# A change to a kernel

A Trainium2 kernel in Tile for eight cores. Each change is traced through the code before it is run; then its result is given, and at the end why.

## The inputs

From the reference program:

~~~python
kernel_name = 'mk_conv_seq_d2_conv_nhwc256_c2f12c'
~~~

The reference program's inputs, by name, type and shape, before any split over the cores:

~~~text
x: bfloat16 [4, 64, 64, 256]
L0_conv_Wf: bfloat16 [256, 32]
L0_conv_bf: bfloat16 [32]
L0_conv_Wg: bfloat16 [256, 32]
L0_conv_bg: bfloat16 [32]
L0_conv_Wh: bfloat16 [256, 128]
L0_conv_bh: bfloat16 [128]
L0_conv_Wo: bfloat16 [128, 256]
L0_conv_bo: bfloat16 [256]
L1_conv_Wq: bfloat16 [256, 256]
L1_conv_Wk: bfloat16 [256, 256]
L1_conv_Wv1: bfloat16 [256, 256]
L1_conv_Wv2: bfloat16 [256, 256]
L1_conv_Wo: bfloat16 [256, 256]
L1_conv_ln_agg_g: bfloat16 [256]
L1_conv_ln_agg_b: bfloat16 [256]
L1_conv_W1: bfloat16 [256, 512]
L1_conv_b1: bfloat16 [512]
L1_conv_W2: bfloat16 [512, 256]
L1_conv_b2: bfloat16 [256]
L1_conv_ln_out_g: bfloat16 [256]
L1_conv_ln_out_b: bfloat16 [256]
~~~

## The kernel

This version passes the check below.

~~~python
import numpy as np
from concourse import bass, mybir
from concourse.libnrt import PhysicalAddress, get_dma_mask_from_physical, logical_to_physical_core_id
from concourse.kernels.custom_comms.operand import DstId, remote_transfer
BF = mybir.dt.bfloat16
F32 = mybir.dt.float32
ALU = mybir.AluOpType
ACTF = mybir.ActivationFunctionType
POOL = mybir.EngineType.Pool
SP = mybir.EngineType.SP
PEE = mybir.EngineType.PE
ACTE = mybir.EngineType.Activation
DVEE = mybir.EngineType.DVE
def input_shard_spec():
    return {"x": (("core_a", "core_b"), None, None, None)}
def _xfer(dst_phys, mask, sem, src, dst):
    pa = PhysicalAddress.from_phys(dst_phys)
    return remote_transfer(
        dst_ids=[DstId(rid=pa.rid, pnc=pa.pnc)], dma_engine_mask=mask, remote_sem=sem.sem, src=src, dst=dst
    )
def _exchange(tc, cc, sem, pairs):
    per = 16 // len(pairs)
    for arm in tc.SwitchCoreId([POOL], n=128):
        me = arm.pa.phys
        free = get_dma_mask_from_physical(me, me ^ 1)
        eng = [e for e in range(16) if free >> e & 1]
        ts = []
        for k, (src, dst) in enumerate(pairs):
            mask = sum(1 << e for e in eng[k * per:(k + 1) * per])
            ts.append(_xfer(me ^ 1, mask, sem, src, dst))
        cc.remote_dma_fused(ts)
    return per * len(pairs)
def _gather_out(tc, cc, sem, src, dst_of_rank, store, acquire):
    for arm in tc.SwitchCoreId([POOL, SP], n=512):
        me = arm.pa.phys
        r = arm.logical % 8
        if r == 0:
            cc.wait_inc(sem, 7 * 8, acquire=acquire)
            store()
            continue
        root = logical_to_physical_core_id(arm.logical - r, arm.node_id_4, trn_type="TRN2")
        free = get_dma_mask_from_physical(me, root)
        eng = [e for e in range(16) if free >> e & 1][:8]
        cc.remote_dma_fused([_xfer(root, sum(1 << e for e in eng), sem, src, dst_of_rank(r))])
RLO, RHI = 2.0 ** -100, 2.0 ** 80
def kernel(tc, ins, outs):
    nc = tc.nc
    out = outs[0]
    hs = [nc.sync.partition_id() % 2, nc.scalar.partition_id() % 2]
    identd = nc.inline_tensor(np.eye(128, dtype=np.float32), name="identd")
    with tc.sbuf_pool(name="flag", bufs=1) as fp:
        flag = fp.tile([128, 8, 16], BF, name="flag")
        bad = fp.tile([128, 1], F32, name="bad")
        _layers(tc, ins, out, hs, identd, flag, bad)
        redo = nc.values_load(bad[0:1, 0:1].bitcast(mybir.dt.int32))
        with tc.If(redo != 0):
            _layers(tc, ins, out, hs, identd, None, None)
def _layers(tc, ins, out, hs, identd, flag, bad):
    nc = tc.nc
    V, S, G, T = nc.vector, nc.scalar, nc.gpsimd, nc.tensor
    safe = flag is None
    NP = 8
    stage = [nc.dram_tensor(f"stage{t}{'s' if safe else ''}", [256, 2, 4, 256], BF) for t in range(NP)]
    from contextlib import ExitStack
    st = ExitStack()
    wp = st.enter_context(tc.sbuf_pool(name="w", bufs=1))
    bigp = st.enter_context(tc.sbuf_pool(name="big", bufs=1))
    sc = ExitStack()
    scp = sc.enter_context(tc.sbuf_pool(name="sc", bufs=1))
    l0 = ExitStack()
    lp = l0.enter_context(tc.sbuf_pool(name="l0", bufs=1, side="right"))
    pp = l0.enter_context(tc.sbuf_pool(name="pp", bufs=4, side="right"))
    xlp = l0.enter_context(tc.sbuf_pool(name="xl", bufs=1, side="right"))
    x = ins["x"]
    xsb = [xlp.tile([128, 16, 256], BF, name=f"xsb{rh}") for rh in range(2)]
    def load_x(rh, t0, t1):
        for ch in range(2):
            eng, h = ((nc.sync, hs[0]), (nc.scalar, hs[1]))[ch]
            o = (h * 32, 32 - h * 32)
            src = x[0, bass.ds(o[rh], 32), bass.ds(o[ch], 32), :].rearrange("(t r) c d -> r c t d", r=2)
            for r in range(2):
                p0 = r * 64 + ch * 32
                eng.dma_start(out=xsb[rh][p0:p0 + 32, t0:t1, :], in_=src[r][:, t0:t1, :])
    load_x(0, 0, 16)
    load_x(1, 0, 16)
    def load(name, shape, src, dt=BF, eng=None):
        early = name in ("identf", "wf1", "wg1", "bfr", "bgr", "wh", "wo0", "bh", "bo", "wq", "wk", "wv1", "wo1", "w2")
        t = (scp if early else wp).tile(shape, dt, name=name)
        (eng or nc.gpsimd).dma_start(out=t[:], in_=src)
        return t
    def w3(k):
        return ins[k][:, :].rearrange("(a p) d -> p a d", p=128)
    def col(k):
        return ins[k][:].rearrange("(a p) -> p a", p=128)
    def row(k):
        return ins[k][:].rearrange("(o d) -> o d", o=1)
    identf = load("identf", [128, 128], identd[:, :], dt=F32)
    wf1 = load("wf1", [128, 2, 32], w3("L0_conv_Wf"))
    wg1 = load("wg1", [128, 2, 32], w3("L0_conv_Wg"))
    bfr = load("bfr", [1, 32], row("L0_conv_bf"))
    bgr = load("bgr", [1, 32], row("L0_conv_bg"))
    wh = load("wh", [128, 2, 128], w3("L0_conv_Wh"))
    wo0 = load("wo0", [128, 256], ins["L0_conv_Wo"][:, :])
    bh = load("bh", [128, 1], ins["L0_conv_bh"][:].rearrange("(d o) -> d o", o=1))
    bo = load("bo", [128, 2], col("L0_conv_bo"))
    wq = load("wq", [128, 2, 256], w3("L1_conv_Wq"))
    wk = load("wk", [128, 2, 256], w3("L1_conv_Wk"))
    wv1 = load("wv1", [128, 2, 256], w3("L1_conv_Wv1"))
    wv2 = load("wv2", [128, 2, 256], w3("L1_conv_Wv2"))
    wo1 = load("wo1", [128, 2, 256], w3("L1_conv_Wo"))
    w1 = load("w1", [128, 2, 512], w3("L1_conv_W1"))
    w2 = load("w2", [128, 4, 256], w3("L1_conv_W2"))
    b1 = load("b1", [128, 4], col("L1_conv_b1"))
    g1 = load("g1", [128, 2], col("L1_conv_ln_agg_g"))
    bb1 = load("bb1", [128, 2], col("L1_conv_ln_agg_b"))
    b2c = load("b2c", [128, 2], col("L1_conv_b2"))
    g2b = load("g2b", [128, 256], row("L1_conv_ln_out_g").to_broadcast([128, 256]))
    b2b = load("b2b", [128, 256], row("L1_conv_ln_out_b").to_broadcast([128, 256]))
    ms = ExitStack()
    ms.enter_context(tc.manual_schedule(engines={PEE, ACTE, DVEE, POOL}))
    ident = wp.tile([128, 128], BF, name="ident")
    V.tensor_copy(ident[:], identf[:])
    wf = scp.tile([128, 2, 4, 32], BF, name="wf")
    wg = scp.tile([128, 2, 4, 32], BF, name="wg")
    V.tensor_copy(wf[:], wf1[:].unsqueeze(2).to_broadcast([128, 2, 4, 32]))
    V.tensor_copy(wg[:], wg1[:].unsqueeze(2).to_broadcast([128, 2, 4, 32]))
    bff = wp.tile([128, 1], F32, name="bff")
    bgf = wp.tile([128, 1], F32, name="bgf")
    bgq = wp.tile([128, 1], F32, name="bgq")
    ones_row = wp.tile([1, 128], BF, name="ones_row")
    V.memset(ones_row[:], 1.0)
    epst = wp.tile([128, 1], F32, name="epst")
    G.memset(epst[:], 1e-5)
    b1f = wp.tile([128, 4], F32, name="b1f")
    bop = wp.tile([128, 2], F32, name="bop")
    idc = wp.tile([128, 2, 256], BF, name="idc")
    wo1c = wp.tile([128, 2, 256], BF, name="wo1c")
    w2c = wp.tile([128, 4, 256], BF, name="w2c")
    def setup_idc():
        V.memset(idc[:], -1.0 / 256.0)
        for a in range(2):
            V.tensor_scalar_add(out=idc[:, a, a * 128:(a + 1) * 128], in0=identf[:], scalar1=-1.0 / 256.0)
    def setup_g():
        V.tensor_copy(g1f[:], g1[:])
        V.tensor_add(out=hb[:], in0=bb1[:], in1=b2c[:])
    def centre(src, dst, n, sm):
        def f1():
            V.reduce_sum(out=sm[:], in_=src[:], axis=mybir.AxisListType.X)
            V.tensor_scalar_mul(out=sm[:], in0=sm[:], scalar1=1.0 / 256.0)
        def f2():
            for k in range(n):
                V.tensor_scalar_sub(out=dst[:, k, :], in0=src[:, k, :], scalar1=sm[:, k:k + 1])
        return [f1, f2]
    g1f = wp.tile([128, 2], F32, name="g1f")
    hb = wp.tile([128, 2], F32, name="hb")
    sm2 = wp.tile([128, 2], F32, name="sm2")
    sm4 = wp.tile([128, 4], F32, name="sm4")
    setup_parts = [setup_idc, setup_g] + centre(wo1, wo1c, 2, sm2) + centre(w2, w2c, 4, sm4)
    Xo = [scp.tile([128, 2, 8, 64], BF, name=f"Xo{q}") for q in range(4)]
    Xt = [scp.tile([128, 2, 8, 64], BF, name=f"Xt{q}") for q in range(4)]
    Xc = bigp.tile([128, 2, 32, 2, 64], BF, name="Xc")
    Xco = bigp.tile([128, 2, 32, 2, 32], BF, name="Xco")
    qT = scp.tile([128, 2, 32, 64], BF, name="qT")
    kT = scp.tile([128, 2, 64, 64], BF, name="kT")
    Bt = bigp.tile([128, 32, 256], BF, name="Bt")
    cc = st.enter_context(
        tc.collective(
            replica_groups=[list(range(8))],
            shared_outs=[t[:] for t in Xt] + [r[:, :, :, :] for r in stage] + ([] if safe else [flag[:]]),
            sems=4 + NP + 1,
        )
    )
    xT = lp.tile([128, 2, 4096], BF, name="xT")
    Fr = lp.tile([128, 4096], BF, name="Fr")
    Gr = lp.tile([128, 2048], BF, name="Gr")
    Vt = lp.tile([128, 32, 130], BF, name="Vt")
    V.memset(Vt[:, :, 128:130], 1.0)
    QB = scp.tile([128, 2, 64, 4, 32], BF, name="QB")
    G.memset(QB[:], 0.0)
    def late_bias():
        ptmp = xtile()
        for a in range(2):
            T.matmul(ptmp[:, a:a + 1], lhsT=wo0[:, a * 128:(a + 1) * 128], rhs=bh[:], start=True, stop=True)
        V.tensor_add(out=bop[:], in0=ptmp[:, 0:2], in1=bo[:])
        ptmp2 = xtile()
        for f in range(4):
            for a in range(2):
                T.matmul(ptmp2[:, f:f + 1], lhsT=w1[:, a, f * 128:(f + 1) * 128], rhs=b2c[:, a:a + 1], start=a == 0, stop=a == 1)
        V.tensor_sub(out=b1f[:], in0=b1[:], in1=ptmp2[:, 0:4])
    def unit(u):
        c0 = u * 512
        def tr():
            pt = xtile(BF, 1024)
            for a in range(2):
                for k in range(4):
                    t = u * 4 + k
                    T.transpose(pt[:, a * 512 + k * 128:a * 512 + (k + 1) * 128], xsb[t // 16][:, t % 16, a * 128:(a + 1) * 128], ident[:])
            pv = pt[:].rearrange("p (a c) -> p a c", a=2)
            if u < 2:
                V.tensor_copy(xT[:, 0, c0:c0 + 512], pv[:, 0])
                S.copy(xT[:, 1, c0:c0 + 512], pv[:, 1])
            else:
                V.tensor_copy(xT[:, :, c0:c0 + 512], pv)
        def fg(w, dst):
            def f():
                pf = xtile()
                for a in range(2):
                    T.matmul(pf[:], lhsT=w[:, a].rearrange("p r d -> p (r d)"), rhs=xT[:, a, c0:c0 + 512], start=a == 0, stop=a == 1)
                if u < 2 and dst is Gr:
                    S.activation(dst[:, c0:c0 + 512], pf[:], ACTF.Identity, bias=bgq[:], scale=0.25)
                elif dst is Fr:
                    V.tensor_scalar_add(out=dst[:, c0:c0 + 512], in0=pf[:], scalar1=bff[:])
                else:
                    V.tensor_scalar(out=dst[:, c0:c0 + 512], in0=pf[:], scalar1=bgf[:], scalar2=0.25, op0=ALU.add, op1=ALU.mult)
            return f
        def v():
            pv = xtile()
            for k in range(4):
                d = c0 + k * 128
                for a in range(2):
                    T.matmul(pv[:, k * 128:(k + 1) * 128], lhsT=xT[:, a, d:d + 128], rhs=wh[:, a, :], start=a == 0, stop=a == 1)
            (S.copy if u < 2 else V.tensor_copy)(Vt[:, u * 4:u * 4 + 4, 0:128], pv[:].rearrange("p (k v) -> p k v", k=4))
        gs = [fg(wg, Gr)] if u < 4 else []
        return [tr, fg(wf, Fr)] + gs + [v]
    psX = l0.enter_context(tc.psum_pool(name="psX", bufs=2))
    psS = l0.enter_context(tc.psum_pool(name="psS", bufs=2))
    psO = l0.enter_context(tc.psum_pool(name="psO", bufs=1))
    def xtile(dt=F32, n=512):
        return psX.tile([128, n], dt, name="xb")
    def proj_qk(w, dst, q, g):
        def f():
            pq = xtile()
            for a in range(2):
                T.matmul(pq[:], lhsT=w[:, a, g * 128:(g + 1) * 128], rhs=Xo[q][:, a].rearrange("p r c -> p (r c)"), start=a == 0, stop=a == 1)
            V.tensor_copy(dst[:, g, q * 8:q * 8 + 8, :].rearrange("p r c -> p (r c)"), pq[:])
        return f
    def spread_q(q, g):
        def f():
            for hh in range(4):
                sl = slice(32 * hh, 32 * hh + 32)
                cp = G.tensor_copy
                if q == 3:
                    cp = (S.copy, S.copy, V.tensor_copy, G.tensor_copy)[hh]
                cp(QB[sl, g, :, hh, q * 8:q * 8 + 8], qT[sl, g, q * 8:q * 8 + 8, :].rearrange("p i l -> p l i"))
        return f
    def proj_b(q, m):
        def f():
            pb = xtile()
            for j in range(2):
                for a in range(2):
                    r = m * 4 + j * 2
                    T.matmul(pb[:, j * 256:(j + 1) * 256], lhsT=Xo[q][:, a, r:r + 2, :].rearrange("p r c -> p (r c)"), rhs=wv1[:, a, :], start=a == 0, stop=a == 1)
            r0 = q * 8 + m * 4
            for k in range(2):
                for rep in range(2):
                    (S.copy if q == 3 else V.tensor_copy)(Bt[64 * rep:64 * rep + 64, r0 + k:r0 + k + 3:2, :], pb[64 * k:64 * k + 64, :].rearrange("p (j d) -> p j d", j=2))
        return f
    def proj_k_other(q, g):
        def f():
            pk = xtile()
            r0 = 32 + q * 8
            for a in range(2):
                T.matmul(pk[:], lhsT=wk[:, a, g * 128:(g + 1) * 128], rhs=Xc[:, a, :, :, r0:r0 + 8].rearrange("p j s r -> p r s j"), start=a == 0, stop=a == 1)
            V.tensor_copy(kT[:, g, r0:r0 + 8, :].rearrange("p r c -> p (r c)"), pk[:])
        return f
    def relayout_other(qt):
        for s in range(2):
            for a in range(2):
                V.tensor_copy(Xc[:, a, :, s, 32 + qt * 8:32 + qt * 8 + 8].rearrange("p j r -> p r j"), Xt[qt][:, a, :, (1 - s) * 32:(1 - s) * 32 + 32])
    def relayout_own(dst, q, a, eng):
        eng(dst[:, a, :, :, q * 8:q * 8 + 8].rearrange("p j s r -> p r s j"), Xo[q][:, a].rearrange("p r (s j) -> p r s j", s=2))
    groups = []
    for qt in range(4):
        k = 0
        while k < 32:
            nk = 2
            groups.append((qt, list(range(k, k + nk))))
            k += nk
    stiles = {}
    def emit_S(n):
        qt, gk = groups[n]
        s = psS.tile([128, 2, 512], F32, name="s")
        for i, kt in enumerate(gk):
            T.matmul(s[:, i, :], lhsT=Fr[:, kt * 128:(kt + 1) * 128], rhs=Gr[:, qt * 512:(qt + 1) * 512], start=True, stop=not safe)
            if safe:
                T.matmul(s[:, i, :], lhsT=ones_row[:], rhs=mrow[:, qt * 512:(qt + 1) * 512], start=False, stop=True)
        stiles[n] = s
    ons, onTs = {}, {}
    def normalise_q(qt, o):
        rD = lp.tile([128, 2, 2, 1], F32, name="rD", bufs=2)
        o4 = o[:, :, 0:258].rearrange("p b (c v) -> p b c v", c=2)
        V.reciprocal(rD[:], o4[:, :, :, 128:129])
        if not safe:
            V.tensor_copy(rall[:, qt * 4:qt * 4 + 4], rD[:].rearrange("p b c o -> p (b c o)"))
        on = lp.tile([128, 2, 2, 128], BF, name="on", bufs=2)
        V.tensor_mul(out=on[:], in0=o4[:, :, :, 0:128], in1=rD[:].to_broadcast([128, 2, 2, 128]))
        ons[qt] = on
    def finish_q(qt):
        q0 = qt * 512
        def f1():
            pt = xtile(BF, 512)
            for c in range(4):
                T.transpose(pt[:, c * 128:(c + 1) * 128], ons[qt][:, c // 2, c % 2, :], ident[:])
            onT = lp.tile([128, 512], BF, name="onT", bufs=2)
            V.tensor_copy(onT[:], pt[:])
            onTs[qt] = onT
        def f2(a):
            def f():
                y = xtile()
                T.matmul(y[:], lhsT=wo0[:, a * 128:(a + 1) * 128], rhs=onTs[qt][:], start=True, stop=True)
                V.scalar_tensor_tensor(out=Xo[qt][:, a].rearrange("p r c -> p (r c)"), in0=y[:], scalar=bop[:, a:a + 1], in1=xT[:, a, q0:q0 + 512], op0=ALU.add, op1=ALU.add)
            return f
        def f3():
            n = _exchange(tc, cc, cc.sems[qt], [(Xo[qt][:], Xt[qt][:])])
            cc.wait_inc(cc.sems[qt], n, acquire=[Xt[qt][:]])
            for a in range(2):
                if qt == 3:
                    relayout_own(Xc, qt, a, S.copy)
                else:
                    relayout_own(Xc, qt, a, G.tensor_copy)
                    relayout_own(Xco, qt, a, G.tensor_copy)
        chain = [[f1], [f2(0)], [f2(1), f3]]
        chain += [[proj_qk(wq, qT, qt, g)] for g in range(2)]
        chain += [[proj_qk(wk, kT, qt, g)] for g in range(2)]
        for g in range(2):
            chain[3 + g].append(spread_q(qt, g))
        bs = [proj_b(qt, m) for m in range(2)]
        return chain, bs
    def other_q(qt):
        return [[lambda: relayout_other(qt)]] + [[proj_k_other(qt, g)] for g in range(2)]
    rall = None if safe else bigp.tile([128, 16], F32, name="rall")
    sched = {}
    mrow = lp.tile([1, 2048], BF, name="mrow") if safe else None
    def row_max():
        for c in range(16):
            mx = lp.tile([128, 8], F32, name="mx", bufs=2)
            for k in range(4):
                s = psS.tile([128, 2, 512], F32, name="s")
                for i in range(2):
                    kb = k * 2 + i
                    T.matmul(s[:, i, :], lhsT=Gr[:, c * 128:(c + 1) * 128], rhs=Fr[:, kb * 512:(kb + 1) * 512], start=True, stop=True)
                V.reduce_max(out=mx[:, k * 2:k * 2 + 2], in_=s[:], axis=mybir.AxisListType.X)
            m1 = lp.tile([128, 1], F32, name="m1", bufs=2)
            V.reduce_max(out=m1[:], in_=mx[:], axis=mybir.AxisListType.X)
            mb = lp.tile([128, 1], BF, name="mb", bufs=2)
            V.tensor_scalar_mul(out=mb[:], in0=m1[:], scalar1=-1.0)
            pm = xtile()
            T.matmul(pm[0:1, 0:128], lhsT=mb[:], rhs=ident[:], start=True, stop=True)
            V.tensor_copy(mrow[:, c * 128:(c + 1) * 128], pm[0:1, 0:128])
    def at(n, fs):
        sched.setdefault(n, []).extend(fs)
    for u in range(2, 0 if safe else 8):
        us = unit(u)
        n0 = (u - 2) * 2
        at(n0, us[:1])
        at(n0 + 1, us[1:])
    at(13, [late_bias])
    for k, f in enumerate(setup_parts):
        at((28, 29, 44, 45, 46, 47)[k], [f])
    for qt in range(3):
        chain, bs = finish_q(qt)
        n0 = 16 * (qt + 1)
        for k, c in enumerate(chain):
            at(n0 + 1 + k, c)
        for k, b in enumerate(bs):
            at(n0 + 9 + k, [b])
        if qt > 0:
            oth = other_q(qt - 1)
            at(n0 + 6, oth[0])
            for k, c in enumerate(oth[1:]):
                at(n0 + 11 + k, c)
    def early_bias():
        pb = xtile()
        for k, r in enumerate((bfr, bgr)):
            rr = scp.tile([1, 4, 32], BF, name=f"brr{k}")
            V.tensor_copy(rr[:], r[:].unsqueeze(1).to_broadcast([1, 4, 32]))
            T.matmul(pb[:, k:k + 1], lhsT=rr[:].rearrange("p a b -> p (a b)"), rhs=ones_row[:, 0:1], start=True, stop=True)
        V.tensor_copy(bff[:], pb[:, 0:1])
        V.tensor_copy(bgf[:], pb[:, 1:2])
        V.tensor_scalar_mul(out=bgq[:], in0=bgf[:], scalar1=0.25)
    u0, u1 = unit(0), unit(1)
    u0[0]()
    early_bias()
    u0[1]()
    u0[2]()
    if safe:
        for f in [u0[3]] + u1 + [f for u in range(2, 8) for f in unit(u)]:
            f()
        row_max()
        emit_S(0)
        emit_S(1)
    else:
        emit_S(0)
        emit_S(1)
        for f in (u1[0], u0[3], u1[1], u1[2]):
            f()
        sched[0].insert(0, u1[3])
    for n, (qt, gk) in enumerate(groups):
        p = pp.tile([128, 2, 512], BF, name="p")
        S.activation(p[:], stiles.pop(n)[:], ACTF.Exp)
        if n + 2 < len(groups):
            emit_S(n + 2)
        if gk[0] == 0:
            o = psO.tile([128, 2, 512], F32, name="o")
        for i, kt in enumerate(gk):
            for c in range(4):
                T.matmul(o[:, c // 2, (c % 2) * 129:(c % 2) * 129 + 129], lhsT=p[:, i, c * 128:(c + 1) * 128], rhs=Vt[:, kt, 0:129], start=kt == 0 and c % 2 == 0, stop=kt == 31 and c % 2 == 1)
        if gk[-1] == 31:
            normalise_q(qt, o)
        for f in sched.get(n, []):
            f()
    chain, last_b = finish_q(3)
    oth = other_q(2)
    oth[0][0]()
    order = [chain[0], oth[1], chain[1], oth[2], chain[2], chain[3], chain[4], chain[5], chain[6]]
    for c in order:
        for f in c:
            f()
    l0.close()
    mp = st.enter_context(tc.sbuf_pool(name="l1", bufs=1, side="right"))
    yp = st.enter_context(tc.sbuf_pool(name="y", bufs=4, side="right"))
    ps2 = st.enter_context(tc.psum_pool(name="ps2", bufs=2))
    ps1 = st.enter_context(tc.psum_pool(name="ps1", bufs=2))
    psH = st.enter_context(tc.psum_pool(name="psH", bufs=1))
    Ct = mp.tile([128, 32, 256], BF, name="Ct")
    E = mp.tile([128, 2, 2, 64, 32], BF, name="E")
    EBs = [mp.tile([128, 2, 2, 2, 128], BF, name=f"EB{k}") for k in range(3)]
    for eb in EBs:
        G.memset(eb[:], 0.0)
    def one(dt=F32, n=512):
        return ps1.tile([128, n], dt, name="one")
    def proj_b_last(m):
        pb = one()
        for j in range(2):
            for a in range(2):
                r = m * 4 + j * 2
                T.matmul(pb[:, j * 256:(j + 1) * 256], lhsT=Xo[3][:, a, r:r + 2, :].rearrange("p r c -> p (r c)"), rhs=wv1[:, a, :], start=a == 0, stop=a == 1)
        for k in range(2):
            for rep in range(2):
                S.copy(Bt[64 * rep:64 * rep + 64, 24 + m * 4 + k:24 + m * 4 + k + 3:2, :], pb[64 * k:64 * k + 64, :].rearrange("p (j d) -> p j d", j=2))
    def proj_k_last(g):
        pk = one()
        for a in range(2):
            T.matmul(pk[:], lhsT=wk[:, a, g * 128:(g + 1) * 128], rhs=Xc[:, a, :, :, 56:64].rearrange("p j s r -> p r s j"), start=a == 0, stop=a == 1)
        S.copy(kT[:, g, 56:64, :].rearrange("p r c -> p (r c)"), pk[:])
    def proj_c(m, eng):
        pc = one()
        for k in range(2):
            j2 = m * 2 + k
            for a in range(2):
                T.matmul(pc[:, k * 256:(k + 1) * 256], lhsT=Xc[:, a, j2].rearrange("p s l -> p (s l)"), rhs=wv2[:, a, :], start=a == 0, stop=a == 1)
        dst = Ct[:, m * 2:m * 2 + 2, :].rearrange("p i d -> p (i d)")
        if eng == 0:
            V.tensor_copy(dst, pc[:])
        else:
            S.copy(dst, pc[:])
    lmax = yp.tile([128, 2048], F32, name="Y")[:, 0:512].rearrange("p (g b j) -> p g b j", g=2, b=4) if safe else None
    sub = None
    def scores(g, lb):
        s = ps2.tile([128, 16, 2, 32], F32, name="two")
        for li in range(16):
            l = lb * 16 + li
            T.matmul(s[:, li].rearrange("p s j -> p (s j)"), lhsT=QB[:, g, l].rearrange("p h i -> p (h i)"), rhs=kT[:, g, l, :], start=True, stop=True)
        dst = E[:, g, :, lb * 16:lb * 16 + 16, :].rearrange("p s l j -> p l s j")
        if safe and sub is None:
            V.tensor_reduce(out=lmax[:, g, lb], in_=s[:].rearrange("p l s j -> p (s j) l"), axis=mybir.AxisListType.X, op=ALU.max)
            return
        if safe:
            d = yp.tile([128, 2048], F32, name="Y")[:, 0:1024].rearrange("p (l j) -> p l j", l=16)
            V.tensor_sub(out=d, in0=s[:].rearrange("p l s j -> p l (s j)"), in1=sub[:, g:g + 1, :].to_broadcast([128, 16, 64]))
            s = d
            dst = E[:, g, :, lb * 16:lb * 16 + 16, :]
            for sp in range(2):
                S.activation(dst[:, sp], s[:, :, sp * 32:sp * 32 + 32], ACTF.Exp, scale=float(1.0 / np.sqrt(32.0)))
            return
        S.activation(dst, s[:], ACTF.Exp, scale=float(1.0 / np.sqrt(32.0)))
    ytiles = {}
    pool_tiles = (0, 2, 3, 4, 5, 6, 8, 9, 10, 12, 13, 14)
    nv = [0]
    def emit_Y(t, pool, lo=0, hi=4):
        pcs = [(j2l, ih) for j2l in range(2) for ih in range(2)]
        k = 3 if t in pool_tiles else 4
        for (j2l, ih) in pcs[k:] if pool else pcs[lo:min(k, hi)]:
            if t > 0 and pool:
                Y = ypp.tile([128, 16, 256], BF, name="Yp")
            else:
                Y = (yp if nv[0] % NR < 4 else y2p).tile([128, 16, 256], BF, name="Y")
                nv[0] += 1
            j2 = t * 2 + j2l
            (G if pool else V).tensor_mul(out=Y[:], in0=Bt[:, ih * 16:ih * 16 + 16, :], in1=Ct[:, j2:j2 + 1, :].to_broadcast([128, 16, 256]))
            ytiles[(t, j2l, ih)] = Y
    Zp = psH.tile([128, 2, 64], F32, name="hbank")
    def zsum(g, lb):
        for li in range(16):
            l = lb * 16 + li
            T.matmul(Zp[:, g], lhsT=ident[:], rhs=E[:, g, :, l, :], start=l == 0, stop=l == 63)
    def open_y():
        nonlocal sp_, y2p, ypp
        sc.close()
        sp_ = st.enter_context(tc.sbuf_pool(name="sm", bufs=2))
        y2p = st.enter_context(tc.sbuf_pool(name="y2", bufs=NR - 4))
        ypp = st.enter_context(tc.sbuf_pool(name="yp", bufs=3))
    NR = 9
    sp_ = y2p = ypp = None
    dgs = {}
    ND = 6
    def emit_EN():
        rb = mp.tile([128, 4, 32 - 2 * ND], BF, name="rb")
        V.tensor_copy(rb[:], rZ[:].rearrange("p (g j) -> p g j", j=32)[:, :, 2 * ND:])
        for gs in range(4):
            e = E[:, gs // 2, gs % 2, :, 2 * ND:]
            V.tensor_mul(out=e, in0=e, in1=rb[:, gs:gs + 1, :].to_broadcast([128, 64, 32 - 2 * ND]))
    def emit_D(t):
        d = sp_.tile([128, 2, 2, 2, 128], BF, name="dg", bufs=2)
        for j2l in range(2):
            for g in range(2):
                for s in range(2):
                    k = g * 64 + s * 32 + t * 2 + j2l
                    S.mul(d[:, j2l, g, s, :], ident[:], rZ[:, k:k + 1])
        dgs[t] = d
    proj_b_last(0)
    proj_b_last(1)
    relayout_other(3)
    for a in range(2):
        relayout_own(Xco, 3, a, G.tensor_copy)
    if not safe:
        scores(0, 0)
        proj_c(0, 0)
        proj_c(1, 0)
        emit_Y(0, False)
        emit_Y(0, True)
        for g in range(2):
            proj_k_last(g)
        scores(0, 1)
        scores(1, 0)
        scores(1, 1)
        zsum(0, 0)
        zsum(0, 1)
        scores(0, 2)
        scores(0, 3)
        scores(1, 2)
        scores(1, 3)
        open_y()
        emit_Y(1, False, 0, 2)
        for g in range(2):
            for lb in range(2 * (1 - g), 4):
                zsum(g, lb)
        for m in range(2, 8):
            proj_c(m, 1)
    else:
        for g in range(2):
            proj_k_last(g)
        for m in range(8):
            proj_c(m, 1)
        for g in range(2):
            for lb in range(4):
                scores(g, lb)
        sub = yp.tile([128, 2048], F32, name="Y")[:, 0:128].rearrange("p (g j) -> p g j", g=2)
        for g in range(2):
            V.tensor_reduce(out=sub[:, g], in_=lmax[:, g].rearrange("p b j -> p j b"), axis=mybir.AxisListType.X, op=ALU.max)
        for g in range(2):
            for lb in range(4):
                scores(g, lb)
        for g in range(2):
            for lb in range(4):
                zsum(g, lb)
        emit_Y(0, False)
        emit_Y(0, True)
        open_y()
        emit_Y(1, False, 0, 2)
    rZ = mp.tile([128, 128], F32, name="rZ")
    V.reciprocal(rZ[:], Zp[:].rearrange("p g j -> p (g j)"))
    emit_Y(1, False, 2, 4)
    emit_D(0)
    eps = 1e-5
    INV = 1.0 / 16.0
    def square(src, ss):
        junk = sp_.tile([128, 256], BF, name="junk", bufs=1)
        S.activation(junk[:], src, ACTF.Square, scale=INV, accum_out=ss)
    def rsqrt(ss):
        rs = sp_.tile([128, 2], F32, name="rs", bufs=4)
        S.activation(rs[:], ss[:], ACTF.Abs_reciprocal_sqrt, bias=epst[:])
        return rs
    def emit_T(t):
        if t >= ND:
            pt = ps1.tile([128, 2, 2, 128], BF, name="one")
            for j2l in range(2):
                for g in range(2):
                    T.transpose(pt[:, j2l, g, :], E[:, g, :, :, t * 2 + j2l].rearrange("p s l -> p (s l)"), ident[:])
            copy_EB(t, pt)
            return
        pt = ps1.tile([128, 2, 2, 128], F32, name="one")
        d = dgs.pop(t)
        for j2l in range(2):
            for g in range(2):
                for s in range(2):
                    T.matmul(pt[64 * s:64 * s + 64, j2l, g, :], lhsT=E[:, g, s, :, t * 2 + j2l], rhs=d[:, j2l, g, s, :], start=True, stop=True)
        copy_EB(t, pt)
    def copy_EB(t, pt):
        eb = EBs[t % 3]
        for s in range(2):
            ps_ = slice(64 * s, 64 * s + 64)
            S.copy(eb[ps_, :, :, s, :], pt[ps_])
    OTs, hns, hnTs, hss, mss, hrs, mrs = {}, {}, {}, {}, {}, {}, {}
    hbank = psH.tile([128, 2, 256], F32, name="hbank")
    mbank = psH.tile([128, 2, 256], F32, name="mbank")
    POs = {}
    NX = 3
    def emit_contr(t, piece):
        if piece == 0:
            POs[t] = ps2.tile([128, 2, 4, 2, 2, 32], F32, name="two")
        PO = POs[t]
        eb = EBs[t % 3]
        j2l, ih = piece // 2, piece % 2
        Y = ytiles.pop((t, j2l, ih))
        for ii in range(16):
            i = ih * 16 + ii
            for g in range(2):
                T.matmul(PO[:, j2l, :, g, :, i:min(i + NX, 32)].rearrange("p h s i -> p s h i"), lhsT=Y[:, ii, g * 128:(g + 1) * 128], rhs=eb[:, j2l, g].rearrange("p s (h i) -> p s h i", h=4)[:, :, :, i:min(i + NX, 32)], start=True, stop=True)
        if piece == 3:
            OT = sp_.tile([128, 2, 2, 64], BF, name="OT")
            for hh in range(4):
                sl = slice(32 * hh, 32 * hh + 32)
                S.copy(OT[sl].rearrange("p g j t -> p j g t"), PO[sl, :, hh].rearrange("p j g s i -> p j g (s i)"))
            OTs[t] = OT
            POs.pop(t)
    def emit_Wo(t):
        OT = OTs.pop(t)
        H = hbank[:, t % 2, :]
        for g in range(2):
            T.matmul(H, lhsT=OT[:, g].rearrange("p j t -> p (j t)"), rhs=wo1c[:, g, :], start=g == 0, stop=False)
        for a in range(2):
            T.matmul(H, lhsT=Xco[:, a, t * 2:t * 2 + 2].rearrange("p j s i -> p (j s i)"), rhs=idc[:, a, :], start=False, stop=a == 1)
        if t % 2 == 0:
            hss[t // 2] = sp_.tile([128, 2], F32, name="hss", bufs=4)
        square(H, hss[t // 2][:, t % 2:t % 2 + 1])
        if t % 2:
            hrs[t // 2] = rsqrt(hss.pop(t // 2))
    def emit_hn(P):
        rs = hrs.pop(P)
        for k in range(2):
            hn = sp_.tile([128, 256], BF, name="hn", bufs=4)
            S.mul(hn[:], hbank[:, k, :], rs[:, k:k + 1])
            hns[P * 2 + k] = hn
    def emit_hT(P):
        hnT = sp_.tile([128, 2, 2, 128], BF, name="hnT", bufs=3)
        hnTs[P] = hnT
        ptr = ps1.tile([128, 2, 2, 128], BF, name="one")
        for k in range(2):
            hn = hns.pop(P * 2 + k)
            for a in range(2):
                T.transpose(ptr[:, a, k, :], hn[:, a * 128:(a + 1) * 128], ident[:])
        for a in range(2):
            S.activation(hnT[:, a], ptr[:, a], ACTF.Identity, bias=hb[:, a:a + 1], scale=g1f[:, a:a + 1])
    Rs, zs = {}, {}
    def emit_M1(P, fp):
        hnT = hnTs[P]
        if fp == 0:
            Rs[P] = sp_.tile([128, 4, 256], BF, name="R")
        R = Rs[P]
        m1 = one()
        for k in range(2):
            f = fp * 2 + k
            for a in range(2):
                T.matmul(m1[:, k * 256:(k + 1) * 256], lhsT=w1[:, a, f * 128:(f + 1) * 128], rhs=hnT[:, a].rearrange("p a b -> p (a b)"), start=a == 0, stop=a == 1)
        for k in range(2):
            f = fp * 2 + k
            S.activation(R[:, f, :], m1[:, k * 256:(k + 1) * 256], ACTF.Relu, bias=b1f[:, f:f + 1])
    def emit_M2(t):
        P, k = t // 2, t % 2
        R, hnT = Rs[P], hnTs[P]
        M = mbank[:, t % 2, :]
        for f in range(4):
            T.matmul(M, lhsT=R[:, f, k * 128:(k + 1) * 128], rhs=w2c[:, f, :], start=f == 0, stop=False)
        for a in range(2):
            T.matmul(M, lhsT=hnT[:, a, k, :], rhs=idc[:, a, :], start=False, stop=a == 1)
        if k == 0:
            mss[P] = sp_.tile([128, 2], F32, name="mss", bufs=4)
        square(M, mss[P][:, k:k + 1])
        if k:
            mrs[P] = rsqrt(mss.pop(P))
    def emit_z(P):
        rs = mrs.pop(P)
        z3 = sp_.tile([128, 2, 256], BF, name="z3", bufs=3)
        z = sp_.tile([128, 2, 256], BF, name="z")
        z2 = z
        for k in range(2):
            S.mul(z[:, k, :], mbank[:, k, :], rs[:, k:k + 1])
        e = V if P == 7 else G
        e.tensor_mul(out=z2[:], in0=z[:], in1=g2b[:].unsqueeze(1).to_broadcast([128, 2, 256]))
        e.tensor_add(out=z3[:], in0=z2[:], in1=b2b[:].unsqueeze(1).to_broadcast([128, 2, 256]))
        zs[P] = z3
        emit_out(P)
    def emit_out(P):
        z3 = zs.pop(P)
        def store():
            for j2l in range(2):
                for s in range(2):
                    p0 = j2l * 64 + s * 32
                    c0 = P * 4 + j2l + s * 32
                    nc.sync.dma_start(out=out[0, 0:32, c0:c0 + 3:2, :], in_=z3[p0:p0 + 32])
            ov = out[:, :, :, :].rearrange("b (p r) (s j) d -> p b r s j d", p=2, s=2)
            sv = stage[P][:, :, :, :].rearrange("(b p r) s j d -> p b r s (j d)", b=4, p=2)
            nc.sync.dma_start(out=ov[0, 1:4, :, :, P * 4:P * 4 + 4, :].rearrange("b r s j d -> b r s (j d)"), in_=sv[0, 1:4])
            for s in range(2):
                nc.sync.dma_start(out=ov[1, :, :, 1 - s, P * 4:P * 4 + 4, :].rearrange("b r j d -> b r (j d)"), in_=sv[1, :, :, s, :])
        def dst_of_rank(r):
            b, hp = r // 2, r % 2
            v = stage[P][b * 64 + hp * 32:b * 64 + hp * 32 + 32, :, :, :]
            return v.rearrange("i s (t j) d -> j s i t d", t=2)
        _gather_out(tc, cc, cc.sems[4 + P], z3[:], dst_of_rank, store, [stage[P][:, :, :, :]])
    emit_T(0)
    emit_D(1)
    N = 16
    def check_range():
        good = mp.tile([128, 144], BF, name="good")
        for v, r in ((good[:, 0:128], rZ[:]), (good[:, 128:144], rall[:])):
            V.tensor_scalar(out=v, in0=r, scalar1=RLO, scalar2=None, op0=ALU.is_ge)
            V.scalar_tensor_tensor(out=v, in0=r, scalar=RHI, in1=v, op0=ALU.is_le, op1=ALU.mult)
        low = mp.tile([128, 1], F32, name="low")
        V.tensor_reduce(out=low[:], in_=good[:], axis=mybir.AxisListType.X, op=ALU.min)
        mine = mp.tile([128, 16], BF, name="mine")
        V.tensor_scalar(out=mine[:], in0=low[:].to_broadcast([128, 16]), scalar1=-1.0, scalar2=1.0, op0=ALU.mult, op1=ALU.add)
        cc.remote_dma_broadcast_einops(flag[:], mine[:], remote_sem=cc.sems[4 + NP], repeat="R p f -> S p R f")
        cc.wait_inc(cc.sems[4 + NP], 16, acquire=[flag[:]])
    tot = mp.tile([128, 1], F32, name="tot")
    ones_f = mp.tile([128, 1], F32, name="ones_f")
    def gather_flags():
        V.tensor_reduce(out=tot[:], in_=flag[:], axis=mybir.AxisListType.XY, op=ALU.max)
        V.memset(ones_f[:], 1.0)
    def all_good():
        p = one()
        T.matmul(p[0:1, 0:1], lhsT=tot[:], rhs=ones_f[:], start=True, stop=True)
        V.tensor_copy(bad[0:1, :], p[0:1, 0:1])
    def ok(P):
        return 0 <= P < N // 2
    for t in range(N + 2):
        even = t % 2 == 0
        P = t // 2
        live = t < N
        if t + 2 < N:
            emit_Y(t + 2, True)
        if t == 3:
            emit_EN()
        if 0 < t and t + 1 < N:
            emit_Y(t + 1, False)
        if t == 2 and not safe:
            check_range()
        if t == 12 and not safe:
            gather_flags()
        if t == N and not safe:
            all_good()
        if live:
            emit_contr(t, 0)
        if t + 1 < N:
            emit_T(t + 1)
        if not even and ok(P - 1) and t < N:
            emit_hT(P - 1)
        if live:
            if t < 8:
                proj_c(8 + t, 1)
            emit_contr(t, 1)
        if t + 2 < ND:
            emit_D(t + 2)
        if 0 <= t - 1 < N:
            emit_Wo(t - 1)
        if even and ok(P - 1):
            emit_hn(P - 1)
        if not even and ok(P - 1):
            emit_M1(P - 1, 0)
        if live:
            emit_contr(t, 2)
        if t == N:
            emit_hT(P - 1)
        if even and ok(P - 2):
            emit_M2(2 * P - 3)
            emit_z(P - 2)
        if not even and ok(P - 1):
            emit_M1(P - 1, 1)
        if live:
            emit_contr(t, 3)
        if not even and ok(P - 1):
            emit_M2(2 * P - 2)
            if t == N + 1:
                emit_M2(2 * P - 1)
                emit_z(P - 1)
    ms.close()
    st.close()
~~~

## The check

Each version is built for the chip and then run in the instruction-level simulator with its race detector on. The run must end, and the outputs must be finite and agree with the reference within bounds. A version can fail by a data race, a semaphore race, a deadlock, NaN or inf, wrong values, a read of memory that it has not written, or a refusal by the build. The simulator fills memory that was never written with NaN and refuses most reads of bytes that still belong to an earlier tile. Tile gives a tile its slot at its first write; tiles of one tag take their slots in the order in which the code first writes them, while other ready work may be reordered; a deadlock over slots is found when the kernel is built.

## Change 1, to the kernel above

~~~diff
--- before.py
+++ after.py
@@ -81,7 +81,8 @@
             for r in range(2):
                 p0 = r * 64 + ch * 32
                 eng.dma_start(out=xsb[rh][p0:p0 + 32, t0:t1, :], in_=src[r][:, t0:t1, :])
-    load_x(0, 0, 16)
+    load_x(0, 0, 4)
+    load_x(0, 4, 16)
     load_x(1, 0, 16)
     def load(name, shape, src, dt=BF, eng=None):
         early = name in ("identf", "wf1", "wg1", "bfr", "bgr", "wh", "wo0", "bh", "bo", "wq", "wk", "wv1", "wo1", "w2")
@@ -196,7 +197,7 @@
                     t = u * 4 + k
                     T.transpose(pt[:, a * 512 + k * 128:a * 512 + (k + 1) * 128], xsb[t // 16][:, t % 16, a * 128:(a + 1) * 128], ident[:])
             pv = pt[:].rearrange("p (a c) -> p a c", a=2)
-            if u < 2:
+            if u < 1:
                 V.tensor_copy(xT[:, 0, c0:c0 + 512], pv[:, 0])
                 S.copy(xT[:, 1, c0:c0 + 512], pv[:, 1])
             else:
@@ -206,7 +207,7 @@
                 pf = xtile()
                 for a in range(2):
                     T.matmul(pf[:], lhsT=w[:, a].rearrange("p r d -> p (r d)"), rhs=xT[:, a, c0:c0 + 512], start=a == 0, stop=a == 1)
-                if u < 2 and dst is Gr:
+                if u < 1 and dst is Gr:
                     S.activation(dst[:, c0:c0 + 512], pf[:], ACTF.Identity, bias=bgq[:], scale=0.25)
                 elif dst is Fr:
                     V.tensor_scalar_add(out=dst[:, c0:c0 + 512], in0=pf[:], scalar1=bff[:])
@@ -219,7 +220,7 @@
                 d = c0 + k * 128
                 for a in range(2):
                     T.matmul(pv[:, k * 128:(k + 1) * 128], lhsT=xT[:, a, d:d + 128], rhs=wh[:, a, :], start=a == 0, stop=a == 1)
-            (S.copy if u < 2 else V.tensor_copy)(Vt[:, u * 4:u * 4 + 4, 0:128], pv[:].rearrange("p (k v) -> p k v", k=4))
+            V.tensor_copy(Vt[:, u * 4:u * 4 + 4, 0:128], pv[:].rearrange("p (k v) -> p k v", k=4))
         gs = [fg(wg, Gr)] if u < 4 else []
         return [tr, fg(wf, Fr)] + gs + [v]
     psX = l0.enter_context(tc.psum_pool(name="psX", bufs=2))
@@ -290,10 +291,10 @@
         rD = lp.tile([128, 2, 2, 1], F32, name="rD", bufs=2)
         o4 = o[:, :, 0:258].rearrange("p b (c v) -> p b c v", c=2)
         V.reciprocal(rD[:], o4[:, :, :, 128:129])
+        on = lp.tile([128, 2, 2, 128], BF, name="on", bufs=2)
+        V.tensor_mul(out=on[:], in0=o4[:, :, :, 0:128], in1=rD[:].to_broadcast([128, 2, 2, 128]))
         if not safe:
             V.tensor_copy(rall[:, qt * 4:qt * 4 + 4], rD[:].rearrange("p b c o -> p (b c o)"))
-        on = lp.tile([128, 2, 2, 128], BF, name="on", bufs=2)
-        V.tensor_mul(out=on[:], in0=o4[:, :, :, 0:128], in1=rD[:].to_broadcast([128, 2, 2, 128]))
         ons[qt] = on
     def finish_q(qt):
         q0 = qt * 512
@@ -347,6 +348,11 @@
             pm = xtile()
             T.matmul(pm[0:1, 0:128], lhsT=mb[:], rhs=ident[:], start=True, stop=True)
             V.tensor_copy(mrow[:, c * 128:(c + 1) * 128], pm[0:1, 0:128])
+    ptiles = {}
+    def do_exp(n):
+        p = pp.tile([128, 2, 512], BF, name="p")
+        S.activation(p[:], stiles.pop(n)[:], ACTF.Exp)
+        ptiles[n] = p
     def at(n, fs):
         sched.setdefault(n, []).extend(fs)
     for u in range(2, 0 if safe else 8):
@@ -378,7 +384,15 @@
         V.tensor_copy(bff[:], pb[:, 0:1])
         V.tensor_copy(bgf[:], pb[:, 1:2])
         V.tensor_scalar_mul(out=bgq[:], in0=bgf[:], scalar1=0.25)
+    hot = wp.tile([128, 512], BF, name="hot")
+    V.memset(hot[:], 0.5)
+    def warm(n, pool=None, name="s"):
+        w = (pool or psS).tile([128, 2, 512] if pool is None else [128, 1, 512], F32, name=name)
+        for k in range(n):
+            T.matmul(w[:, k % 2 if pool is None else 0, :], lhsT=hot[:, 0:128], rhs=hot[:], start=True, stop=True)
     u0, u1 = unit(0), unit(1)
+    if not safe:
+        warm(8)
     u0[0]()
     early_bias()
     u0[1]()
@@ -392,12 +406,14 @@
     else:
         emit_S(0)
         emit_S(1)
+        do_exp(0)
         for f in (u1[0], u0[3], u1[1], u1[2]):
             f()
         sched[0].insert(0, u1[3])
     for n, (qt, gk) in enumerate(groups):
-        p = pp.tile([128, 2, 512], BF, name="p")
-        S.activation(p[:], stiles.pop(n)[:], ACTF.Exp)
+        if n not in ptiles:
+            do_exp(n)
+        p = ptiles.pop(n)
         if n + 2 < len(groups):
             emit_S(n + 2)
         if gk[0] == 0:
@@ -411,8 +427,8 @@
             f()
     chain, last_b = finish_q(3)
     oth = other_q(2)
-    oth[0][0]()
-    order = [chain[0], oth[1], chain[1], oth[2], chain[2], chain[3], chain[4], chain[5], chain[6]]
+    W = lambda n: [lambda: warm(n)]
+    order = [W(5), chain[0], W(2), chain[1], chain[2], oth[0], W(2), oth[1], oth[2], chain[3], chain[4], chain[5], chain[6]]
     for c in order:
         for f in c:
             f()
@@ -524,10 +540,11 @@
     for a in range(2):
         relayout_own(Xco, 3, a, G.tensor_copy)
     if not safe:
+        proj_c(0, 0)
+        emit_Y(0, False, 0, 2)
         scores(0, 0)
-        proj_c(0, 0)
-        proj_c(1, 0)
-        emit_Y(0, False)
+        proj_c(1, 1)
+        emit_Y(0, False, 2, 4)
         emit_Y(0, True)
         for g in range(2):
             proj_k_last(g)
@@ -578,8 +595,8 @@
         junk = sp_.tile([128, 256], BF, name="junk", bufs=1)
         S.activation(junk[:], src, ACTF.Square, scale=INV, accum_out=ss)
     def rsqrt(ss):
-        rs = sp_.tile([128, 2], F32, name="rs", bufs=4)
-        S.activation(rs[:], ss[:], ACTF.Abs_reciprocal_sqrt, bias=epst[:])
+        rs = sp_.tile([128, 2], F32, name="rs", bufs=6)
+        S.activation(rs[:, 0:ss.shape[-1]], ss[:], ACTF.Abs_reciprocal_sqrt, bias=epst[:])
         return rs
     def emit_T(t):
         if t >= ND:
@@ -601,6 +618,7 @@
         for s in range(2):
             ps_ = slice(64 * s, 64 * s + 64)
             S.copy(eb[ps_, :, :, s, :], pt[ps_])
+    N = 16
     OTs, hns, hnTs, hss, mss, hrs, mrs = {}, {}, {}, {}, {}, {}, {}
     hbank = psH.tile([128, 2, 256], F32, name="hbank")
     mbank = psH.tile([128, 2, 256], F32, name="mbank")
@@ -621,7 +639,7 @@
             OT = sp_.tile([128, 2, 2, 64], BF, name="OT")
             for hh in range(4):
                 sl = slice(32 * hh, 32 * hh + 32)
-                S.copy(OT[sl].rearrange("p g j t -> p j g t"), PO[sl, :, hh].rearrange("p j g s i -> p j g (s i)"))
+                (V.tensor_copy if t == N - 1 and hh > 1 else S.copy)(OT[sl].rearrange("p g j t -> p j g t"), PO[sl, :, hh].rearrange("p j g s i -> p j g (s i)"))
             OTs[t] = OT
             POs.pop(t)
     def emit_Wo(t):
@@ -634,7 +652,9 @@
         if t % 2 == 0:
             hss[t // 2] = sp_.tile([128, 2], F32, name="hss", bufs=4)
         square(H, hss[t // 2][:, t % 2:t % 2 + 1])
-        if t % 2:
+        if t >= N - 2:
+            hrs[t] = rsqrt(hss[t // 2][:, t % 2:t % 2 + 1])
+        elif t % 2:
             hrs[t // 2] = rsqrt(hss.pop(t // 2))
     def emit_hn(P):
         rs = hrs.pop(P)
@@ -642,6 +662,31 @@
             hn = sp_.tile([128, 256], BF, name="hn", bufs=4)
             S.mul(hn[:], hbank[:, k, :], rs[:, k:k + 1])
             hns[P * 2 + k] = hn
+    def emit_hn1(t):
+        hn = sp_.tile([128, 256], BF, name="hn", bufs=4)
+        S.mul(hn[:], hbank[:, t % 2, :], hrs.pop(t)[:, 0:1])
+        hns[t] = hn
+    def emit_hT1(t):
+        hnT = sp_.tile([128, 2, 2, 128], BF, name="hnT", bufs=3)
+        hnTs[t] = hnT
+        ptr = ps1.tile([128, 2, 128], BF, name="one")
+        hn = hns.pop(t)
+        for a in range(2):
+            T.transpose(ptr[:, a, :], hn[:, a * 128:(a + 1) * 128], ident[:])
+        for a in range(2):
+            V.tensor_scalar(out=hnT[:, a, 0], in0=ptr[:, a], scalar1=g1f[:, a:a + 1], scalar2=hb[:, a:a + 1], op0=ALU.mult, op1=ALU.add)
+    def emit_M11(t):
+        R = sp_.tile([128, 4, 256], BF, name="R")
+        Rs[t] = R
+        m1 = one()
+        for f in range(4):
+            for a in range(2):
+                T.matmul(m1[:, f * 128:(f + 1) * 128], lhsT=w1[:, a, f * 128:(f + 1) * 128], rhs=hnTs[t][:, a, 0], start=a == 0, stop=a == 1)
+        for f in range(4):
+            if f % 2:
+                S.activation(R[:, f, 0:128], m1[:, f * 128:(f + 1) * 128], ACTF.Relu, bias=b1f[:, f:f + 1])
+            else:
+                V.tensor_scalar(out=R[:, f, 0:128], in0=m1[:, f * 128:(f + 1) * 128], scalar1=b1f[:, f:f + 1], scalar2=0.0, op0=ALU.add, op1=ALU.max)
     def emit_hT(P):
         hnT = sp_.tile([128, 2, 2, 128], BF, name="hnT", bufs=3)
         hnTs[P] = hnT
@@ -668,17 +713,33 @@
             S.activation(R[:, f, :], m1[:, k * 256:(k + 1) * 256], ACTF.Relu, bias=b1f[:, f:f + 1])
     def emit_M2(t):
         P, k = t // 2, t % 2
-        R, hnT = Rs[P], hnTs[P]
+        solo = t >= N - 2
+        R, hnT = (Rs[t], hnTs[t]) if solo else (Rs[P], hnTs[P])
+        c = 0 if solo else k
         M = mbank[:, t % 2, :]
         for f in range(4):
-            T.matmul(M, lhsT=R[:, f, k * 128:(k + 1) * 128], rhs=w2c[:, f, :], start=f == 0, stop=False)
+            T.matmul(M, lhsT=R[:, f, c * 128:(c + 1) * 128], rhs=w2c[:, f, :], start=f == 0, stop=False)
         for a in range(2):
-            T.matmul(M, lhsT=hnT[:, a, k, :], rhs=idc[:, a, :], start=False, stop=a == 1)
+            T.matmul(M, lhsT=hnT[:, a, c, :], rhs=idc[:, a, :], start=False, stop=a == 1)
         if k == 0:
             mss[P] = sp_.tile([128, 2], F32, name="mss", bufs=4)
         square(M, mss[P][:, k:k + 1])
+        if solo:
+            mrs[t] = rsqrt(mss[P][:, k:k + 1])
+        elif k:
+            mrs[P] = rsqrt(mss.pop(P))
+    zl = []
+    def emit_z1(t):
+        k = t % 2
+        if k == 0:
+            zl.append(sp_.tile([128, 2, 256], BF, name="z3", bufs=3))
+        z3 = zl[0]
+        z = sp_.tile([128, 2, 256], BF, name="z")
+        V.scalar_tensor_tensor(out=z[:, 0], in0=mbank[:, k, :], scalar=mrs.pop(t)[:, 0:1], in1=g2b[:], op0=ALU.mult, op1=ALU.mult)
+        V.tensor_add(out=z3[:, k], in0=z[:, 0], in1=b2b[:])
         if k:
-            mrs[P] = rsqrt(mss.pop(P))
+            zs[t // 2] = z3
+            emit_out(t // 2)
     def emit_z(P):
         rs = mrs.pop(P)
         z3 = sp_.tile([128, 2, 256], BF, name="z3", bufs=3)
@@ -686,7 +747,7 @@
         z2 = z
         for k in range(2):
             S.mul(z[:, k, :], mbank[:, k, :], rs[:, k:k + 1])
-        e = V if P == 7 else G
+        e = V if P == 6 else G
         e.tensor_mul(out=z2[:], in0=z[:], in1=g2b[:].unsqueeze(1).to_broadcast([128, 2, 256]))
         e.tensor_add(out=z3[:], in0=z2[:], in1=b2b[:].unsqueeze(1).to_broadcast([128, 2, 256]))
         zs[P] = z3
@@ -711,7 +772,6 @@
         _gather_out(tc, cc, cc.sems[4 + P], z3[:], dst_of_rank, store, [stage[P][:, :, :, :]])
     emit_T(0)
     emit_D(1)
-    N = 16
     def check_range():
         good = mp.tile([128, 144], BF, name="good")
         for v, r in ((good[:, 0:128], rZ[:]), (good[:, 128:144], rall[:])):
@@ -734,7 +794,7 @@
         V.tensor_copy(bad[0:1, :], p[0:1, 0:1])
     def ok(P):
         return 0 <= P < N // 2
-    for t in range(N + 2):
+    for t in range(N):
         even = t % 2 == 0
         P = t // 2
         live = t < N
@@ -748,8 +808,6 @@
             check_range()
         if t == 12 and not safe:
             gather_flags()
-        if t == N and not safe:
-            all_good()
         if live:
             emit_contr(t, 0)
         if t + 1 < N:
@@ -764,14 +822,16 @@
             emit_D(t + 2)
         if 0 <= t - 1 < N:
             emit_Wo(t - 1)
+        if t == N - 1:
+            emit_hn1(N - 2)
         if even and ok(P - 1):
             emit_hn(P - 1)
         if not even and ok(P - 1):
             emit_M1(P - 1, 0)
         if live:
             emit_contr(t, 2)
-        if t == N:
-            emit_hT(P - 1)
+        if t == N - 1:
+            emit_hT1(N - 2)
         if even and ok(P - 2):
             emit_M2(2 * P - 3)
             emit_z(P - 2)
@@ -781,8 +841,20 @@
             emit_contr(t, 3)
         if not even and ok(P - 1):
             emit_M2(2 * P - 2)
-            if t == N + 1:
-                emit_M2(2 * P - 1)
-                emit_z(P - 1)
+    emit_M11(N - 2)
+    emit_Wo(N - 1)
+    emit_hn1(N - 1)
+    warm(2, ps1, "one")
+    emit_M2(N - 3)
+    emit_z(6)
+    emit_hT1(N - 1)
+    warm(1, ps1, "one")
+    emit_M2(N - 2)
+    emit_M11(N - 1)
+    emit_z1(N - 2)
+    if not safe:
+        all_good()
+    emit_M2(N - 1)
+    emit_z1(N - 1)
     ms.close()
     st.close()
~~~

### Trace

1. The diff in order.
- `load_x(0, 0, 16)` splits into t 0:4 and 4:16 of `xsb[0]`.
- `unit`: unit 1's ScalarE evacuations, and both `Vt` copies, go to VectorE.
- `normalise_q`: the `rall` copy follows the `on` multiply.
- `do_exp`/`ptiles`: exp 0 is issued early, tag `p`.
- `hot` (1024 B, pool `w`) and `warm`: matmuls into tag `s` (psS) or `one` (ps1).
- `order`: `relayout_other(2)` follows `chain[2]`; warms are added.
- `proj_c(0,0)` and half of `emit_Y(0)` precede `scores(0,0)`.
- `rs`: bufs 6, width from `ss`.
- `N` is defined earlier; half of the last `OT` copy goes to VectorE.
- New `emit_hn1`, `emit_hT1`, `emit_M11`, `emit_z1` handle tiles 14 and 15 singly. `emit_Wo`, `emit_M2`, `emit_z` and the loop end follow; `all_good` moves.

2. Loads. Does the split leave a row unread or unordered? Each call writes `xsb[rh][p0:p0 + 32, t0:t1, :]`, so 0:4 and 4:16 cover 0:16 on each partition block. Unit 0 reads t 0..3, unit 1 reads 4..7; Tile tracks both writers. Complete.

3. Early PSUM slots. psS has two slots of two banks; psX takes two banks and psO two, eight in all as before. The fast pass first writes warm (slot 0), S0 (slot 1), S1 (slot 0), then S2 in slot 1. Does S2 wait on something later in a queue? Its predecessor S0 is read by `do_exp(0)`, issued before the loop, while `emit_S(2)` comes inside trip n=0. Warm's tile has only TensorE writers, so S1 need only follow them. Trip 0 takes `ptiles.pop(0)`; trip 1 calls `do_exp(1)`; trip 63 does likewise and issues no new S. S2 reads Fr columns 512:768, written by `u1[1]` before the loop. `hot` is memset before any warm in both passes.

4. `order` after the loop. `oth[0]` is `[lambda: relayout_other(2)]`, a list like the rest. It reads `Xt[2]`, acquired by `cc.wait_inc(cc.sems[2], ...)` in quarter 2's chain, and writes Xc rows 48:56; `oth[1]` and `oth[2]` read those afterwards. `f3` of quarter 3 writes rows 24:32, disjoint. Semaphore counts are untouched. `chain[3]` onward only needs Xo[3], filled by `chain[1]` and `chain[2]`.

5. `emit_Y(0)` halves. Tile 0 is in `pool_tiles`, so k=3: 0:2 gives (0,0),(0,1), needing Ct[:,0]; 2:min(3,4) gives (1,0), needing Ct[:,1]; Pool takes (1,1). All use `Ct[0:2]` from `proj_c(0,0)`, issued first, after `relayout_other(3)`. Bt rows 24:32 come from `proj_b_last`, also earlier. `nv` runs 0,1,2,3 as before.

6. Last `OT` copy. `PO` is 1024 fp32, two banks. ScalarE reads partitions 0:64, VectorE 64:128. Could the two collide? The Trainium skill's "PSUM — Partial Sum Buffer" page places collisions per bank and 32-partition quadrant; `sl` is exactly one quadrant, so the engines never share one. Input and output start on the same partition. Both are fp32 PSUM reads and bf16 SBUF writes.

7. Loop end, keys. At t=14: `emit_Wo(13)` sets `hrs[6]`, `emit_hn(6)` uses it, then M2(11) and z(5). At t=15: hT(6), Wo(14) sets `hrs[14]`, hn1(14), M1(6,0), hT1(14), M1(6,1), M2(12). Afterwards: M11(14), Wo(15), hn1(15), M2(13), z(6), hT1(15), M2(14), M11(15), z1(14), `all_good`, M2(15), z1(15). Pair keys run no further than 0..7 and solo keys are 14, 15, so no dictionary entry is overwritten. M2(13) has k=1 and sets `mrs[6]`; z(6) pops it.

8. Banks `hbank` and `mbank`. Wo(15) writes half 1; its start clears bits of the whole bank. Does that hurt half 0? Group 14 has already stopped and hn1(14) has been issued, so nothing accumulates there again. `mbank`: M2(14) overwrites half 0 after z(6) reads both halves; M2(15) overwrites half 1, also read by z(6). z1(14) reads half 0, whose data a bit clear does not touch. Engine pairs on one bank are ordered by Tile, since each bank is one tensor.

9. Slots. `R`, bufs 2: Rs[6], then Rs[14] over Rs[5] (last reader M2(11), t=14), then Rs[15] over Rs[6] (last reader M2(13), issued before M11(15)). `hnT`, bufs 3: hT(6), 14, 15 replace hT(3), hT(4), hT(5), whose final reader M2(11) is at t=14. `z3`, bufs 3: pair 7 takes pair 4's slot, held only by that gather's sends or stores, which do not depend on pair 7. `one`: every tile's reader is issued soon after; warm's tile has none. All waits point backwards in issue order.

10. Partial writes. Solo `hnT[:, a, 0]` and `R[:, f, 0:128]` are written; M2 reads with c=0, thus `hnT[:, a, 0, :]` and `R[:, f, 0:128]`. `rs[:, 0:1]` is written and only column 0 read. `hss[7]` columns 0 and 1 are each squared before use. `z[:, 0]` only is used; `z3` has k=0 and k=1 filled before `emit_out(7)`.

11. Operands and values. hT1: bf16 PSUM times g1f plus hb, both fp32 `[P,1]`, matching the old Identity activation. M11: add bias then max 0 equals Relu. z1: one PSUM input with SBUF g2b, rs scalar fp32; (m·rs)·g2b + b2b is the old formula. The four groups in M11's bank run one after another.

12. Space, late phase, bytes: w 10176, big 41024, flag 288, l1 40000, y 32768, y2 40960, yp 24576, sm 20416; total 210208. The "SBUF — State Buffer" page leaves about 208 KiB. The remainder is about 2,600, with growth of 1088. Before `sc` closes: 83392 + 10176 + 41024 + 288 + 40000 + 32768 = 207648. Both fit, though builder reservations are not printed.

13. `all_good` still follows `gather_flags` (t=12) and precedes `values_load(bad)`; Tile orders that read.

14. Weighing: no step leads to a failure. The riskiest new access is M11(15) reusing Rs[6]'s slot, closed by `emit_M2(N - 3)` standing before `emit_M11(N - 1)`. The remaining doubt is the thin SBUF margin. The forecast is that the version passes.

Verdict before the run: it passes the check (chance of passing: 85 in 100).

### Result

The version passed the check.

## Why change 1 passed

A near version deadlocked:

~~~text
concourse.bass_interp.DeadlockException: Deadlock detected!
Core 0, ins I-2393, BassTilePoolBoundary (release boundary of pool sc) from kernel.py::515 deadlocked waiting for instruction I-11324, InstMatmult from kernel.py::392 to complete in instruction I-2393
Core 0, ins I-2393, BassTilePoolBoundary (release boundary of pool sc) from kernel.py::515 deadlocked waiting for instruction I-12309, InstMatmult from kernel.py::392 to complete in instruction I-2393
Core 0, ins I-2394, BassTilePoolBoundary (alloc boundary of pool sm) from kernel.py::516 deadlocked waiting for instruction I-2393, BassTilePoolBoundary (release boundary of pool sc) from kernel.py::515 to complete in instruction I-2394
[cut]
~~~

From that version to this one:

~~~diff
--- before.py
+++ after.py
@@ -385,5 +385,5 @@
         V.tensor_copy(bgf[:], pb[:, 1:2])
         V.tensor_scalar_mul(out=bgq[:], in0=bgf[:], scalar1=0.25)
-    hot = scp.tile([128, 512], BF, name="hot")
+    hot = wp.tile([128, 512], BF, name="hot")
     V.memset(hot[:], 0.5)
     def warm(n, pool=None, name="s"):
~~~

The easiest place to break was the home of `hot`. The tail calls `warm(2, ps1, "one")` and `warm(1, ps1, "one")` after the loop, and each runs `T.matmul(w[:, ...], lhsT=hot[:, 0:128], rhs=hot[:], ...)`. Pool `sc` is closed long before that: `open_y` runs `sc.close()` and then opens `sm`, `y2` and `yp`, which the layer-1 code uses. The line that keeps it right is `hot = wp.tile([128, 512], BF, name="hot")`: pool `w` is entered on `st`, which closes only at the end.

The near version differs in that line alone, with `scp.tile`. Its message says the release boundary of pool `sc` (I-2393) waits for two matmuls, I-11324 and I-12309, both from one source line, and that the alloc boundary of pool `sm` (I-2394) waits for I-2393. Line 392, counted from the diff's hunk header, is the `T.matmul` in `warm`, and both numbers lie far above I-2393, so they are late `warm` matmuls, likely one for each tail call. They stand in TensorE's order behind work that needs `sm` tiles such as `dg` and `OT`, so the release waits on matmuls that cannot come until the release is done. The rule, which the message fits, is that a pool's release waits for every accessor of its tiles.

On a chip. No chip run of this version is shown, and a pass in the simulator leaves that open.

The trace in hindsight. The outcome was right, but the deciding point was never tested. Step 1 lists "`hot` (1024 B, pool `w`)" and step 12 counts it there, yet no step asks whether that pool outlives the tail warms. Step 9 looks only at the PSUM slot: "warm's tile has none" is true of readers of `w` and says nothing of the operand `hot`. Step 14 names the `R` slot as the riskiest access; that reuse is sound, but it is not the place nearest to failure.

The recount of step 12 gives 210208 late and 207648 before `sc` closes. The pass settles its doubt over the thin SBUF margin.

To carry over. When a change adds a late reader of a tile, check that the tile's pool is still open there; a pool closed earlier, whose release later pools wait for, deadlocks the kernel if that reader stands in its engine's order behind work that needs those later pools.
